# A change to a kernel

A Trainium2 kernel in Tile for eight cores. Each change is traced through the code before it is run; then its result is given, and at the end why.

## The inputs

From the reference program:

~~~python
kernel_name = 'mk_decoder_postln_d1_seqx_r8_868f24'
~~~

The reference program's inputs, by name, type and shape, before any split over the cores:

~~~text
x: bfloat16 [128, 64, 128]
ctx_1024: bfloat16 [128, 64, 128]
L0_attn_q_proj: bfloat16 [128, 128]
L0_attn_k_proj: bfloat16 [128, 128]
L0_attn_v_proj: bfloat16 [128, 128]
L0_attn_o_proj: bfloat16 [128, 128]
L0_xattn_W_Q: bfloat16 [16, 128, 8]
L0_xattn_W_K: bfloat16 [16, 128, 8]
L0_xattn_W_V: bfloat16 [16, 128, 8]
L0_xattn_g_w: bfloat16 [128, 128]
L0_xattn_g_b: bfloat16 [128]
L0_xattn_out_w: bfloat16 [128, 128]
L0_xattn_out_b: bfloat16 [128]
L0_ffn_expert_sel: bfloat16 [32, 128]
L0_ffn_keys: bfloat16 [32, 128, 64]
L0_ffn_values: bfloat16 [32, 64, 128]
~~~

## The kernel

This version passes the check below.

~~~python
import numpy as np
import ml_dtypes
from concourse import mybir
from concourse.kernels.custom_comms.mesh import tile_mesh_allgather_device
F32 = mybir.dt.float32
BF = mybir.dt.bfloat16
I32 = mybir.dt.int32
A = mybir.AluOpType
AF = mybir.ActivationFunctionType
X = mybir.AxisListType.X
NCORE = 8
NB = 16
S = 64
T = NB * S
H, HD, D = 16, 8, 128
NE, ES = 32, 64
GT = 512
NG = T // GT
TG = GT // 128
BIG = 1e30
SCALE = 1.0 / np.sqrt(8.0)
SAFE = 40.0
def input_shard_spec():
    ax = ("core_a", "core_b", "hbm")
    return {"x": (ax, None, None), "ctx_1024": (ax, None, None)}
def _consts():
    p = np.arange(128)
    head = p // 8
    ident = np.eye(128)
    cmat = np.eye(128) - 1.0 / 128
    blk16 = (head[:, None] == np.arange(16)[None, :]).astype(np.float64)
    bones8 = (head[:, None] == head[None, :]) / 8.0
    ones128 = np.full((128, 128), 1.0 / 128)
    msk4 = (head[:, None] % 4 == np.arange(4)[None, :]).astype(np.float64)
    dsel = np.zeros((128, 4, 32))
    for j in range(4):
        dsel[:, j, 8 * j : 8 * j + 8] = 1.0
    r = np.arange(64)
    lt = np.zeros((128, 128))
    lt[:64] = np.tile(np.where(r[None, :] > r[:, None], -BIG, 0.0), (1, 2))
    ln = np.zeros((128, 128))
    ln[:64] = np.tile(np.where(r[:, None] > r[None, :], -BIG, 0.0), (1, 2))
    i64 = np.zeros((128, 64))
    i64[:64] = np.eye(64)
    i64x2 = np.tile(np.eye(64), (2, 1))
    caus = (r[None, :] >= (p % 64)[:, None]).astype(np.float64)
    names = dict(ident=ident, cmat=cmat, blk16=blk16, bones8=bones8, ones128=ones128, msk4=msk4,
                 dsel=dsel.reshape(128, 128), lt=lt, ln=ln, i64=i64, i64x2=i64x2, caus=caus)
    off, cols, o = {}, [], 0
    for k, v in names.items():
        off[k] = (o, v.shape[1])
        cols.append(v)
        o += v.shape[1]
    cb = np.concatenate(cols, 1).astype(ml_dtypes.bfloat16)
    e = p % 8
    base = (np.arange(0, 8, 2, dtype=np.float32) + 0.4 * 8) / (1.4 * 8)
    power = np.arange(-32, 32, dtype=np.float32) / 512.0
    scale = base[None, :] ** power[:, None]
    inv = 1.0 / 10000.0 ** (np.arange(4, dtype=np.float32) / 4)
    ang = np.arange(64, dtype=np.float32)[:, None] * inv[None, :]
    gam = 1.0 - np.exp(np.linspace(np.log(1.0 / 32.0), np.log(1.0 / 512.0), 16)).astype(np.float32)
    n = np.arange(64)
    tabs = []
    for sgn in (1, -1):
        sc = scale[:, e // 2].T * 1.0 if sgn == 1 else 1.0 / scale[:, e // 2].T
        dec = gam[head][:, None].astype(np.float64) ** (sgn * n[None, :])
        tabs.append(np.cos(ang)[:, e // 2].T * sc * dec)
        tabs.append(np.sin(ang)[:, e // 2].T * sc * dec)
    cf = np.concatenate(tabs, 1).astype(np.float32)
    return cb, off, cf
def kernel(tc, ins, outs):
    nc = tc.nc
    cb_np, off, cf_np = _consts()
    cb_d = nc.inline_tensor(cb_np, name="constb")
    cf_d = nc.inline_tensor(cf_np, name="constf")
    x_d, c_d, out = ins["x"], ins["ctx_1024"], outs[0]
    with tc.sbuf_pool(name="per", bufs=1) as per:
        def tile(shape, dt, name):
            return per.tile(shape, dt, name=name)
        x_tok = tile([128, 8, 128], BF, "x_tok")
        c_tok = tile([128, 8, 128], BF, "c_tok")
        cb = tile([128, cb_np.shape[1]], BF, "cb")
        cf = tile([128, 4, 64], F32, "cf")
        nc.scalar.dma_start(out=cb[:], in_=cb_d[:, :])
        nc.sync.dma_start(out=x_tok[:], in_=x_d[:, :, :].flatten().rearrange("(t p d) -> p t d", p=128, d=128))
        wq, wk, wv, wo, wg, wow = (tile([128, 128], BF, f"w{i}") for i in range(6))
        for w, nm in ((wq, "L0_attn_q_proj"), (wk, "L0_attn_k_proj"), (wv, "L0_attn_v_proj"),
                      (wo, "L0_attn_o_proj"), (wg, "L0_xattn_g_w"), (wow, "L0_xattn_out_w")):
            nc.sync.dma_start(out=w[:], in_=ins[nm][:, :])
        nc.scalar.dma_start(out=c_tok[:], in_=c_d[:, :, :].flatten().rearrange("(t p d) -> p t d", p=128, d=128))
        nc.scalar.dma_start(out=cf[:], in_=cf_d[:, :].rearrange("p (a b) -> p a b", a=4))
        w2q, w2k, w2v = (tile([128, 16, 8], BF, f"w2{i}") for i in range(3))
        for w, nm in ((w2k, "L0_xattn_W_K"), (w2v, "L0_xattn_W_V"), (w2q, "L0_xattn_W_Q")):
            nc.gpsimd.dma_start(out=w[:], in_=ins[nm][:, :, :].rearrange("h d e -> d h e"))
        gb = tile([128, 1], BF, "gb")
        ob = tile([128, 1], BF, "ob")
        nc.gpsimd.dma_start(out=gb[:], in_=ins["L0_xattn_g_b"][:].unsqueeze(1))
        nc.gpsimd.dma_start(out=ob[:], in_=ins["L0_xattn_out_b"][:].unsqueeze(1))
        sel = tile([32, 128], BF, "sel")
        nc.sync.dma_start(out=sel[:], in_=ins["L0_ffn_expert_sel"][:, :])
        keys = tile([128, 32, 64], BF, "keys")
        nc.sync.dma_start(out=keys[:], in_=ins["L0_ffn_keys"][:, :, :].rearrange("e d f -> d e f"))
        vals = tile([128, 16, 128], BF, "vals")
        nc.sync.dma_start(out=vals[:], in_=ins["L0_ffn_values"][:, :, :].rearrange("e (a c) v -> (e a) c v", a=4))
        def C(k):
            o, n = off[k]
            return cb[:, o : o + n]
        ident, cmat, msk4 = C("ident"), C("cmat"), C("msk4")
        dsel = C("dsel").rearrange("p (j c) -> p j c", j=4)
        caus = C("caus")
        eps = tile([128, 1], F32, "eps")
        nc.vector.memset(eps[:], 1e-5)
        ones_row = tile([1, 512], BF, "ones_row")
        nc.vector.memset(ones_row[:], 1.0)
        mskf = tile([128, 4], F32, "mskf")
        nc.vector.tensor_copy(mskf[:], msk4)
        vexp1 = tile([128, 32, 4, 32], BF, "vexp1")
        vexp2 = tile([128, 32, 4, 32], BF, "vexp2")
        nc.gpsimd.memset(vexp1[:], 0.0)
        nc.gpsimd.memset(vexp2[:], 0.0)
        xT = [tile([128, GT], BF, f"xT{g}") for g in range(NG)]
        cT = [tile([128, GT], BF, f"cT{g}") for g in range(NG)]
        qT = tile([128, T], BF, "qT")
        kT = tile([128, T], BF, "kT")
        qexp = tile([128, 4, T], BF, "qexp")
        k2 = [tile([128, GT], BF, f"k2{g}") for g in range(NG)]
        k2exp = [tile([128, 4, GT], BF, f"k2exp{g}") for g in range(NG)]
        attnT = [tile([128, GT], BF, f"attnT{g}") for g in range(NG)]
        wT = {k: tile([128, 128], BF, f"wT_{k}") for k in ("q", "k", "v", "o", "g", "ow", "q2r", "k2r", "v2c")}
        obr = tile([1, 128], BF, "obr")
        selT = tile([128, 32], BF, "selT")
        flag = tile([1, 1], I32, "flag")
        with tc.psum_pool(name="ps0", bufs=1) as pp, tc.sbuf_pool(name="sb0", bufs=2) as sb:
            def ps(tag, bufs=2):
                return pp.tile([128, 512], F32, name=tag, tag=tag, bufs=bufs)
            mm = nc.tensor.matmul
            for g in range(NG):
                p = ps("mm", 4)
                for t in range(TG):
                    mm(p[:, t * 128 : (t + 1) * 128], x_tok[:, g * TG + t], ident, start=t == 0, stop=True, skip_group_check=True)
                nc.vector.tensor_copy(xT[g][:], p[:])
            pw = ps("w")
            for i, (k, w) in enumerate((("q", wq), ("k", wk), ("v", wv))):
                mm(pw[:, i * 128 : (i + 1) * 128], w[:], ident, start=i == 0, stop=True, skip_group_check=True)
            for i, k in enumerate(("q", "k", "v")):
                nc.scalar.copy(wT[k][:], pw[:, i * 128 : (i + 1) * 128])
            for g in range(NG):
                sl = slice(g * GT, (g + 1) * GT)
                p = ps("mm", 4)
                mm(p[:], wT["q"][:], xT[g][:], start=True, stop=True)
                nc.scalar.copy(qT[:, sl], p[:])
                p = ps("mm", 4)
                mm(p[:], wT["k"][:], xT[g][:], start=True, stop=True)
                nc.scalar.copy(kT[:, sl], p[:])
            qk = sb.tile([128, 2, 16], F32, name="qkm")
            nc.vector.tensor_reduce(qk[:, 0], qT[:].rearrange("p (b n) -> p b n", n=64), X, A.max, apply_absolute_value=True)
            nc.vector.tensor_reduce(qk[:, 1], kT[:].rearrange("p (b n) -> p b n", n=64), X, A.max, apply_absolute_value=True)
            prod = sb.tile([128, 16], F32, name="prod")
            nc.vector.tensor_tensor(prod[:], qk[:, 0], qk[:, 1], A.mult)
            blkf = sb.tile([128, 16], F32, name="blkf")
            nc.vector.tensor_copy(blkf[:], C("blk16"))
            pb = ps("w")
            mm(pb[:16, 0:16], blkf[:], prod[:], start=True, stop=True)
            badm = sb.tile([16, 1], F32, name="badm")
            nc.vector.tensor_reduce(badm[:], pb[:16, 0:16], X, A.max)
            badb = sb.tile([16, 1], BF, name="badb")
            nc.vector.tensor_single_scalar(badb[:], badm[:], SAFE / SCALE, A.is_le)
            ones16 = sb.tile([16, 1], BF, name="ones16")
            nc.vector.memset(ones16[:], 1.0)
            pb2 = ps("w")
            mm(pb2[:1, 0:1], badb[:], ones16[:], start=True, stop=True)
            nc.vector.tensor_single_scalar(flag[:], pb2[:1, 0:1], 15.5, A.is_ge)
            for j in range(4):
                nc.vector.tensor_scalar_mul(qexp[:, j], qT[:], mskf[:, j : j + 1])
            for g in range(NG):
                p = ps("mm", 4)
                for t in range(TG):
                    mm(p[:, t * 128 : (t + 1) * 128], xT[g][:, t * 128 : (t + 1) * 128], wT["v"][:], start=t == 0, stop=True, skip_group_check=True)
                put_vexp(nc, vexp1, g, p)
            pw = ps("w")
            mm(pw[:, 0:128], wo[:], cmat, start=True, stop=True, skip_group_check=True)
            mm(pw[:, 128:256], wow[:], cmat, start=False, stop=True, skip_group_check=True)
            mm(pw[:, 256:384], wg[:], ident, start=False, stop=True, skip_group_check=True)
            mm(pw[:, 384:416], sel[:], ident[0:32, 0:32], start=False, stop=True, skip_group_check=True)
            for i, k in enumerate(("o", "ow", "g")):
                nc.scalar.copy(wT[k][:], pw[:, i * 128 : (i + 1) * 128])
            nc.scalar.copy(selT[:], pw[:, 384:416])
            pw = ps("w")
            mm(pw[:1, 0:128], ob[:], cmat, start=True, stop=True)
            nc.scalar.copy(obr[:], pw[:1, 0:128])
            for k, w in (("q2r", w2q), ("k2r", w2k)):
                o = wT[k][:].rearrange("p (a two) -> p a two", two=2)
                i = w[:].rearrange("p h (a two) -> p (h a) two", two=2)
                nc.vector.tensor_scalar_mul(o[:, :, 0], i[:, :, 1], -1.0)
                nc.vector.tensor_copy(o[:, :, 1], i[:, :, 0])
            vs = sb.tile([128, 16], F32, name="vs")
            nc.vector.tensor_reduce(vs[:], w2v[:], X, A.add)
            nc.vector.tensor_scalar_mul(vs[:], vs[:], 0.125)
            nc.vector.tensor_tensor(wT["v2c"][:].rearrange("p (h e) -> p h e", e=8), w2v[:],
                                    vs[:].unsqueeze(2).broadcast_to([128, 16, 8]), A.subtract)
            for g in range(NG):
                p = ps("mm", 4)
                for t in range(TG):
                    mm(p[:, t * 128 : (t + 1) * 128], c_tok[:, g * TG + t], ident, start=t == 0, stop=True, skip_group_check=True)
                nc.scalar.copy(cT[g][:], p[:])
                pa, pr = ps("mm", 4), ps("mm", 4)
                mm(pa[:], w2k[:].rearrange("p h e -> p (h e)"), cT[g][:], start=True, stop=True)
                mm(pr[:], wT["k2r"][:], cT[g][:], start=True, stop=True)
                ka = sb.tile([128, GT], BF, name="ka")
                kr = sb.tile([128, GT], BF, name="kr")
                rot(nc, ka, pa, cf[:, 2])
                rot(nc, kr, pr, cf[:, 3])
                nc.vector.tensor_tensor(k2[g][:], ka[:], kr[:], A.add)
                for j in range(4):
                    nc.vector.tensor_scalar_mul(k2exp[g][:, j], k2[g][:], mskf[:, j : j + 1])
                p = ps("mm", 4)
                for t in range(TG):
                    mm(p[:, t * 128 : (t + 1) * 128], cT[g][:, t * 128 : (t + 1) * 128], wT["v2c"][:], start=t == 0, stop=True, skip_group_check=True)
                put_vexp(nc, vexp2, g, p)
        ok = nc.values_load(flag[0:1, 0:1], min_val=0, max_val=1, skip_runtime_bounds_check_because="is_ge yields 0 or 1")
        with tc.If(ok > 0) as cond:
            attention_fast(tc, nc, qexp, kT, vexp1, attnT, C, dsel)
        with cond.Else():
            attention_exact(tc, nc, qexp, kT, vexp1, attnT, C)
        every = tile([128, 8, 8 * 128], BF, "every")
        yo = tile([128, 8, 128], BF, "yo")
        with tc.psum_pool(name="ps2", bufs=1) as pp, tc.sbuf_pool(name="sb2", bufs=2) as sb:
            mm = nc.tensor.matmul
            def ps(tag, bufs):
                return pp.tile([128, 512], F32, name=tag, tag=tag, bufs=bufs)
            def norm(p, lhs, name, ebias):
                sq = sb.tile([128, GT], BF, name="sq")
                nc.scalar.activation(sq[:], p, AF.Square)
                pv = ps("st", 1)
                mm(pv[:, :GT], lhs, sq[:], start=True, stop=True)
                l = sb.tile([128, GT], F32, name="lnv")
                nc.scalar.activation(l[:], pv[:, :GT], AF.Ln, bias=ebias)
                r = sb.tile([128, GT], F32, name="rstd")
                nc.scalar.activation(r[:], l[:], AF.Exp, scale=-0.5)
                return r
            for g in range(NG):
                pz = ps("z", 1)
                mm(pz[:], wT["o"][:], attnT[g][:], start=True, stop=False)
                mm(pz[:], cmat, xT[g][:], start=False, stop=True)
                r = norm(pz[:], C("ones128"), "ln1", eps[:])
                y1 = sb.tile([128, GT], BF, name="y1")
                nc.vector.tensor_tensor(y1[:], pz[:], r[:], A.mult)
                pqr = pp.tile([128, 2, 512], F32, name="av", tag="av", bufs=1)
                pq, pr = pqr[:, 0], pqr[:, 1]
                mm(pq[:], w2q[:].rearrange("p h e -> p (h e)"), y1[:], start=True, stop=True)
                mm(pr[:], wT["q2r"][:], y1[:], start=True, stop=True)
                qa = sb.tile([128, GT], BF, name="qa")
                qr = sb.tile([128, GT], BF, name="qr")
                rot(nc, qa, pq, cf[:, 0])
                rot(nc, qr, pr, cf[:, 1])
                pg = ps("z", 1)
                mm(pg[:], wT["g"][:], y1[:], start=True, stop=True)
                hg = sb.tile([128, GT], BF, name="hg")
                nc.vector.tensor_scalar(hg[:], pg[:], gb[:], None, A.add)
                hc = sb.tile([128, GT], F32, name="hc")
                nc.vector.tensor_scalar_max(hc[:], hg[:], -44.0)
                u = sb.tile([128, GT], F32, name="u")
                nc.scalar.activation(u[:], hc[:], AF.Exp, scale=-1.0)
                nc.scalar.activation(u[:], u[:], AF.Ln, bias=1.0)
                sg = sb.tile([128, GT], BF, name="sg")
                nc.scalar.activation(sg[:], u[:], AF.Exp, scale=-1.0)
                wgt = sb.tile([128, GT], BF, name="wgt")
                nc.vector.tensor_tensor(wgt[:], hg[:], sg[:], A.mult)
                pret = pp.tile([128, 2, 512], F32, name="av", tag="av", bufs=1)
                for pair in range(TG // 2):
                    psc = pp.tile([128, 4, 512], F32, name="big", tag="big", bufs=1)
                    for tl in range(2):
                        for j in range(4):
                            for b in range(2):
                                for gg in range(4):
                                    c0 = (pair * 2 + tl) * 128 + b * 64
                                    o = psc[64 * b : 64 * b + 64, gg, (tl * 4 + j) * 64 : (tl * 4 + j + 1) * 64]
                                    rows = slice(32 * gg, 32 * gg + 32)
                                    lw = k2exp[g][rows, j, c0 : c0 + 64]
                                    mm(o, lw, qa[rows, c0 : c0 + 64], start=True, stop=False, tile_position=(32 * gg, 64 * b), skip_group_check=True)
                                    mm(o, lw, qr[rows, c0 : c0 + 64], start=False, stop=True, tile_position=(32 * gg, 64 * b), skip_group_check=True)
                    sim = sb.tile([128, 4, 512], BF, name="sim")
                    for gg in range(4):
                        nc.vector.tensor_tensor(sim[:, gg].rearrange("p (a n) -> p a n", n=64), psc[:, gg].rearrange("p (a n) -> p a n", n=64),
                                                caus.unsqueeze(1).broadcast_to([128, 8, 64]), A.mult)
                    for tl in range(2):
                        t = pair * 2 + tl
                        for j in range(4):
                            for b in range(2):
                                for gg in range(4):
                                    rows = slice(64 * b, 64 * b + 64)
                                    mm(pret[32 * gg : 32 * gg + 32, b, t * 64 : (t + 1) * 64],
                                       vexp2[rows, (g * TG + t) * 4 + gg, j], sim[rows, gg, (tl * 4 + j) * 64 : (tl * 4 + j + 1) * 64],
                                       start=j == 0, stop=j == 3, tile_position=(64 * b, 32 * gg), skip_group_check=True)
                ret = pret[:, :, 0 : GT // 2].rearrange("p b (t n) -> p t b n", n=64)
                sq = sb.tile([128, GT], BF, name="sq")
                nc.scalar.activation(sq[:].rearrange("p (t b n) -> p t b n", b=2, n=64), ret, AF.Square)
                pv = ps("st", 1)
                mm(pv[:], C("bones8"), sq[:], start=True, stop=True)
                l = sb.tile([128, GT], F32, name="lnv")
                nc.scalar.activation(l[:], pv[:], AF.Ln, bias=eps[:])
                r = sb.tile([128, GT], F32, name="rstd")
                nc.scalar.activation(r[:], l[:], AF.Exp, scale=-0.5)
                rn = sb.tile([128, GT], BF, name="rn")
                nc.vector.tensor_tensor(rn[:].rearrange("p (t b n) -> p t b n", b=2, n=64), ret,
                                        r[:].rearrange("p (t b n) -> p t b n", b=2, n=64), A.mult)
                wr = sb.tile([128, GT], BF, name="wr")
                nc.vector.tensor_tensor(wr[:], rn[:], wgt[:], A.mult)
                pz = ps("z", 1)
                mm(pz[:], wT["ow"][:], wr[:], start=True, stop=False)
                mm(pz[:], cmat, y1[:], start=False, stop=False)
                mm(pz[:], obr[:], ones_row[:, :GT], start=False, stop=True)
                r = norm(pz[:], C("ones128"), "ln2", eps[:])
                y2 = sb.tile([128, GT], BF, name="y2")
                nc.vector.tensor_tensor(y2[:], pz[:], r[:], A.mult)
                pl = ps("st", 1)
                for t in range(TG):
                    mm(pl[:, t * 32 : (t + 1) * 32], y2[:, t * 128 : (t + 1) * 128], selT[:], start=t == 0, stop=True, skip_group_check=True)
                lg = sb.tile([128, TG, 32], F32, name="lg")
                nc.vector.tensor_scalar_max(lg[:].rearrange("p t e -> p (t e)"), pl[:, : TG * 32], -80.0)
                gt_ = sb.tile([128, TG, 32], F32, name="gt")
                nc.scalar.activation(gt_[:], lg[:], AF.Exp, scale=-1.0)
                nc.vector.tensor_scalar_add(gt_[:], gt_[:], 1.0)
                nc.vector.reciprocal(gt_[:], gt_[:])
                m8 = sb.tile([128, TG, 8], F32, name="m8")
                gr = sb.tile([128, TG, 32], F32, name="gr")
                for t in range(TG):
                    nc.vector.max(m8[:, t], gt_[:, t])
                nc.vector.memset(m8[:, :, 4:8], -1.0)
                for t in range(TG):
                    nc.vector.match_replace(gr[:, t], m8[:, t], gt_[:, t], 0.0)
                gate = sb.tile([128, TG, 32, 4], BF, name="gate")
                nc.vector.tensor_tensor(gate[:], gt_[:].unsqueeze(3).broadcast_to([128, TG, 32, 4]),
                                        gr[:].unsqueeze(3).broadcast_to([128, TG, 32, 4]), A.subtract)
                pgb = ps("st", 1)
                for t in range(TG):
                    mm(pgb[:, t * 128 : (t + 1) * 128], gate[:, t].rearrange("p e r -> p (e r)"), ident, start=t == 0, stop=True, skip_group_check=True)
                gbc = sb.tile([128, GT], BF, name="gbc")
                nc.scalar.copy(gbc[:], pgb[:])
                po = ps("z", 1)
                for t in range(TG):
                    mm(po[:, t * 128 : (t + 1) * 128], y2[:, t * 128 : (t + 1) * 128], ident, start=t == 0, stop=False, skip_group_check=True)
                kf = keys[:].rearrange("p e f -> p (e f)").rearrange("p (m c) -> p m c", c=16)
                for c in range(16):
                    if c % 4 == 0:
                        ph4 = pp.tile([128, 4, 512], F32, name="big", tag="big", bufs=1)
                    ph = ph4[:, c % 4]
                    mm(ph[:], kf[:, :, c], y2[:], start=True, stop=True)
                    hh = sb.tile([128, GT], BF, name="hh", bufs=4)
                    if c % 3 == 0:
                        nc.vector.scalar_tensor_tensor(hh[:], ph[:], 0.0, gbc[:], A.max, A.mult)
                    else:
                        hr = sb.tile([128, GT], BF, name="hr", bufs=4)
                        nc.scalar.activation(hr[:], ph[:], AF.Relu)
                        (nc.vector if c % 3 == 1 else nc.gpsimd).tensor_tensor(hh[:], hr[:], gbc[:], A.mult)
                    for t in range(TG):
                        mm(po[:, t * 128 : (t + 1) * 128], hh[:, t * 128 : (t + 1) * 128], vals[:, c], start=False, stop=c == 15, skip_group_check=True)
                st = sb.tile([128, TG, 6], F32, name="bnst")
                mv = sb.tile([128, TG, 2], F32, name="mv")
                rs = sb.tile([128, TG], F32, name="rs3")
                for t in range(TG):
                    nc.vector.bn_stats(st[:, t], po[:, t * 128 : (t + 1) * 128])
                    nc.vector.bn_aggr(mv[:, t], st[:, t])
                nc.scalar.activation(rs[:], mv[:, :, 1], AF.Ln, bias=eps[:])
                nc.scalar.activation(rs[:], rs[:], AF.Exp, scale=-0.5)
                for t in range(TG):
                    nc.vector.tensor_scalar(yo[:, g * TG + t], po[:, t * 128 : (t + 1) * 128], mv[:, t, 0:1], rs[:, t : t + 1], A.subtract, A.mult)
        tile_mesh_allgather_device(tc, every[:], yo[:].rearrange("p t d -> p (t d)"), "R p f -> S p R f", replica_groups=[list(range(8))])
        nc.sync.dma_start(out=out[:, :, :].flatten().rearrange("(r t p d) -> p (r t) d", r=8, t=8, p=128),
                          in_=every[:].rearrange("p r (t d) -> p (r t) d", d=128))
def put_vexp(nc, vexp, g, p):
    base = vexp[:, g * TG * 4 : (g + 1) * TG * 4]
    src = p[:].rearrange("p (a j d) -> p a j d", j=4, d=8)
    for j in range(4):
        nc.scalar.copy(base[:, :, j, 8 * j : 8 * j + 8], src[:, :, j])
def rot(nc, out, p, tab):
    nc.vector.tensor_tensor(out[:].rearrange("p (b n) -> p b n", n=64), p[:].rearrange("p (b n) -> p b n", n=64),
                            tab.unsqueeze(1).broadcast_to([128, GT // 64, 64]), A.mult)
def attention_fast(tc, nc, qexp, kT, vexp1, attnT, C, dsel):
    mm = nc.tensor.matmul
    with tc.psum_pool(name="ps1", bufs=1) as pp, tc.sbuf_pool(name="sb1", bufs=2) as sb:
        for g in range(NG):
            pav = pp.tile([128, 2, 512], F32, name="pav", tag="pav", bufs=1)
            pden = pp.tile([128, 2, 512], F32, name="pden", tag="pden", bufs=1)
            for pair in range(TG // 2):
                psc = pp.tile([128, 4, 512], F32, name="psc", tag="psc", bufs=1)
                for gg in range(4):
                    mm(psc[:, gg], C("lt"), C("i64").unsqueeze(1).broadcast_to([128, 8, 64]), start=True, stop=False, skip_group_check=True)
                for tl in range(2):
                    for b in range(2):
                        for gg in range(4):
                            rows = slice(32 * gg, 32 * gg + 32)
                            c0 = g * GT + (pair * 2 + tl) * 128 + b * 64
                            mm(psc[64 * b : 64 * b + 64, gg, tl * 256 : (tl + 1) * 256], kT[rows, c0 : c0 + 64], qexp[rows, :, c0 : c0 + 64],
                               start=False, stop=True, tile_position=(32 * gg, 64 * b), skip_group_check=True)
                P = sb.tile([128, 4, 512], BF, name="P")
                for gg in range(4):
                    nc.scalar.activation(P[:, gg], psc[:, gg], AF.Exp, scale=SCALE)
                for tl in range(2):
                    t = pair * 2 + tl
                    for j in range(4):
                        for b in range(2):
                            for gg in range(4):
                                rows = slice(64 * b, 64 * b + 64)
                                rhs = P[rows, gg, (tl * 4 + j) * 64 : (tl * 4 + j + 1) * 64]
                                kw = dict(start=j == 0, stop=j == 3, tile_position=(64 * b, 32 * gg), skip_group_check=True)
                                mm(pav[32 * gg : 32 * gg + 32, b, t * 64 : (t + 1) * 64], vexp1[rows, (g * TG + t) * 4 + gg, j], rhs, **kw)
                                mm(pden[32 * gg : 32 * gg + 32, b, t * 64 : (t + 1) * 64], dsel[rows, j], rhs, **kw)
            l = sb.tile([128, 2, GT // 2], F32, name="lden")
            nc.scalar.activation(l[:], pden[:, :, : GT // 2], AF.Ln)
            r = sb.tile([128, 2, GT // 2], F32, name="rden")
            nc.scalar.activation(r[:], l[:], AF.Exp, scale=-1.0)
            nc.vector.tensor_tensor(attnT[g][:].rearrange("p (t b n) -> p t b n", b=2, n=64),
                                    pav[:, :, : GT // 2].rearrange("p b (t n) -> p t b n", n=64),
                                    r[:].rearrange("p b (t n) -> p t b n", n=64), A.mult)
def attention_exact(tc, nc, qexp, kT, vexp1, attnT, C):
    mm = nc.tensor.matmul
    with tc.psum_pool(name="ps1x", bufs=1) as pp, tc.sbuf_pool(name="sb1x", bufs=1) as sb:
        for t in range(8):
            psc = pp.tile([128, 4, 512], F32, name="pscx", tag="a")
            for gg in range(4):
                mm(psc[:, gg, 0:256], C("ln"), C("i64").unsqueeze(1).broadcast_to([128, 4, 64]), start=True, stop=False, skip_group_check=True)
            for b in range(2):
                for gg in range(4):
                    for j in range(4):
                        rows = slice(32 * gg, 32 * gg + 32)
                        c0 = t * 128 + b * 64
                        mm(psc[64 * b : 64 * b + 64, gg, j * 64 : (j + 1) * 64], qexp[rows, j, c0 : c0 + 64], kT[rows, c0 : c0 + 64],
                           start=False, stop=True, tile_position=(32 * gg, 64 * b), skip_group_check=True)
            sc = psc[:, :, 0:256].rearrange("p g (j s) -> p g j s", s=64)
            m = sb.tile([128, 4, 4], F32, name="mx")
            nc.vector.tensor_reduce(m[:], sc, X, A.max)
            P = sb.tile([128, 4, 4, 64], F32, name="Px")
            nc.vector.tensor_tensor(P[:], sc, m[:].unsqueeze(3).broadcast_to([128, 4, 4, 64]), A.subtract)
            nc.scalar.activation(P[:], P[:], AF.Exp, scale=SCALE)
            den = sb.tile([128, 4, 4], F32, name="denx")
            nc.vector.tensor_reduce(den[:], P[:], X, A.add)
            nc.vector.reciprocal(den[:], den[:])
            Pb = sb.tile([128, 4, 4, 64], BF, name="Pbx")
            nc.vector.tensor_tensor(Pb[:], P[:], den[:].unsqueeze(3).broadcast_to([128, 4, 4, 64]), A.mult)
            PT = sb.tile([128, 16, 64], BF, name="PTx")
            ppt = pp.tile([128, 2, 2, 512], F32, name="pptx", tag="b")
            for b in range(2):
                rows = slice(64 * b, 64 * b + 64)
                for h in range(16):
                    mm(ppt[rows, b, h // 8, (h % 8) * 64 : (h % 8 + 1) * 64], Pb[rows, h // 4, h % 4], C("i64x2")[rows],
                       start=True, stop=True, tile_position=(64 * b, 64 * b), skip_group_check=True)
                nc.vector.tensor_copy(PT[rows].rearrange("p (a h) n -> p a (h n)", a=2), ppt[rows, b])
            pav = pp.tile([128, 2, 512], F32, name="pavx", tag="a")
            for j in range(4):
                for b in range(2):
                    for gg in range(4):
                        rows = slice(64 * b, 64 * b + 64)
                        mm(pav[32 * gg : 32 * gg + 32, b, 0:64], vexp1[rows, t * 4 + gg, j], PT[rows, gg * 4 + j],
                           start=j == 0, stop=j == 3, tile_position=(64 * b, 32 * gg), skip_group_check=True)
            nc.vector.tensor_copy(attnT[t // TG][:, (t % TG) * 128 : (t % TG + 1) * 128].rearrange("p (b n) -> p b n", n=64), pav[:, :, 0:64])
~~~

## The check

Each version is built for the chip and then run in the instruction-level simulator with its race detector on. The run must end, and the outputs must be finite and agree with the reference within bounds. A version can fail by a data race, a semaphore race, a deadlock, NaN or inf, wrong values, a read of memory that it has not written, or a refusal by the build. The simulator fills memory that was never written with NaN and refuses most reads of bytes that still belong to an earlier tile. Tile gives a tile its slot at its first write; tiles of one tag take their slots in the order in which the code first writes them, while other ready work may be reordered; a deadlock over slots is found when the kernel is built.

## Change 1, to the kernel above

~~~diff
--- before.py
+++ after.py
@@ -152,24 +152,32 @@
                 p = ps("mm", 4)
                 mm(p[:], wT["k"][:], xT[g][:], start=True, stop=True)
                 nc.scalar.copy(kT[:, sl], p[:])
-            qk = sb.tile([128, 2, 16], F32, name="qkm")
-            nc.vector.tensor_reduce(qk[:, 0], qT[:].rearrange("p (b n) -> p b n", n=64), X, A.max, apply_absolute_value=True)
-            nc.vector.tensor_reduce(qk[:, 1], kT[:].rearrange("p (b n) -> p b n", n=64), X, A.max, apply_absolute_value=True)
-            prod = sb.tile([128, 16], F32, name="prod")
-            nc.vector.tensor_tensor(prod[:], qk[:, 0], qk[:, 1], A.mult)
-            blkf = sb.tile([128, 16], F32, name="blkf")
-            nc.vector.tensor_copy(blkf[:], C("blk16"))
-            pb = ps("w")
-            mm(pb[:16, 0:16], blkf[:], prod[:], start=True, stop=True)
-            badm = sb.tile([16, 1], F32, name="badm")
-            nc.vector.tensor_reduce(badm[:], pb[:16, 0:16], X, A.max)
-            badb = sb.tile([16, 1], BF, name="badb")
-            nc.vector.tensor_single_scalar(badb[:], badm[:], SAFE / SCALE, A.is_le)
-            ones16 = sb.tile([16, 1], BF, name="ones16")
+            pn = ps("w")
+            pk = ps("w")
+            for src, dst in ((qT, pn), (kT, pk)):
+                for g in range(NG):
+                    sl = slice(g * GT, (g + 1) * GT)
+                    sq = sb.tile([128, GT], BF, name="sqb", bufs=4)
+                    nc.vector.tensor_tensor(sq[:], src[:, sl], src[:, sl], A.mult)
+                    mm(dst[32 * g : 32 * g + 16, :], C("blk16"), sq[:], start=True, stop=True, tile_position=(0, 32 * g))
+            nqk = sb.tile([128, 2, 8], F32, name="nqk")
+            prod = sb.tile([128, 8], F32, name="prod")
+            bmax = sb.tile([128, 1], F32, name="bmax")
+            bok = sb.tile([128, 1], BF, name="bok")
+            pf = ps("mm", 4)
+            ones16 = sb.tile([128, 1], BF, name="ones16")
             nc.vector.memset(ones16[:], 1.0)
-            pb2 = ps("w")
-            mm(pb2[:1, 0:1], badb[:], ones16[:], start=True, stop=True)
-            nc.vector.tensor_single_scalar(flag[:], pb2[:1, 0:1], 15.5, A.is_ge)
+            for g in range(NG):
+                rows = slice(32 * g, 32 * g + 16)
+                for i, src in enumerate((pn, pk)):
+                    nc.vector.tensor_reduce(nqk[rows, i], src[rows, :].rearrange("p (b n) -> p b n", n=64), X, A.max)
+                nc.vector.tensor_tensor(prod[rows], nqk[rows, 0], nqk[rows, 1], A.mult)
+                nc.vector.tensor_reduce(bmax[rows], prod[rows], X, A.max)
+                nc.vector.tensor_single_scalar(bok[rows], bmax[rows], (SAFE / SCALE) ** 2, A.is_le)
+                mm(pf[:1, g : g + 1], bok[rows], ones16[rows], start=True, stop=True, tile_position=(32 * g, 0))
+            fsum = sb.tile([1, 1], F32, name="fsum")
+            nc.vector.tensor_reduce(fsum[:], pf[:1, 0:NG], X, A.add)
+            nc.vector.tensor_single_scalar(flag[:], fsum[:], 16.0 * NG - 0.5, A.is_ge)
             for j in range(4):
                 nc.vector.tensor_scalar_mul(qexp[:, j], qT[:], mskf[:, j : j + 1])
             for g in range(NG):
~~~

### Trace

1. Diff, hunk by hunk. There is a single hunk.
- Removed: `qk`, the old `prod`, `blkf`, `pb`, `badm`, `badb`, the [16,1] `ones16` and `pb2`, with their DVE reductions and two matmuls.
- Added: two PSUM tiles `pn` and `pk` on tag "w" (two slots), and four bf16 square tiles `sqb` (four slots).
- Added: four matmuls into `dst[32 * g : 32 * g + 16, :]` at column tiles 0 and 32.
- Added: small tiles `nqk`, `prod`, `bmax`, `bok` and `ones16` of 128 partitions, of which rows 0-15 and 32-47 are used.
- Added: `pf` on tag "mm" (four slots), and two matmuls into `pf[:1, g : g + 1]` with `tile_position=(32 * g, 0)`.
- Altered: `flag` comes from `fsum`, the sum of two columns, compared with `16.0 * NG - 0.5`.

2. Squares and norm matmuls. NG = 1024 // 512 = 2.
- Trip one is src = qT, g = 0: `sq` = qT[:, 0:512] squared, bf16 [128,512]. The matmul takes `C("blk16")` [128,16] as stationary and `sq` as moving, so the output is [16,512] fp32, which is 2 KiB and exactly one bank.
- The next trip, g = 1, writes pn[32:48]. The last trip is kT, g = 1, into pk[32:48].
- The stationary starts at partition 0 and the output at 32g, so tile position (0, 32g) agrees with both.
- Who writes qT and kT? The `nc.scalar.copy(qT[:, sl], p[:])` pair above does, in full, for both g. Tile tracks those reads.

3. Do the two `start=True` matmuls in one bank of `pn` damage each other? g = 0 touches quadrant 0 and g = 1 touches quadrant 1. The Trainium skill's PSUM page makes the zero region one bank by the quadrants written, so neither clears the other. It also lets different column tiles write disjoint partitions of one bank at once. Both use the full row span, so no pair of distinct row tiles exists here.

4. Slots of tag "w". The q/k/v `pw` takes slot 0 and `pn` takes slot 1. `pk` needs slot 0, freed by the three `nc.scalar.copy(wT[k][:], ...)`. Those copies need only `pw`. The next `pw` (for `wo`) waits for `pn` to be released by its two `tensor_reduce` reads, which need only the norm matmuls. No cycle arises. The pool holds 4 + 2 = 6 banks of 8, as before.

5. The `sqb` tag has four slots for four tiles, so nothing is reused. Growth is 4 KiB per partition. The persistent tiles come to roughly 80 KiB against about 208 KiB usable, so space closes.

6. DVE work per group.
- g = 0: rows 0:16. `nqk[0:16, 0]` is the max of pn[0:16] seen as [16,8,64], giving [16,8]; the same for pk.
- `prod[rows]` is [16,8], `bmax[rows]` is [16,1], `bok[rows]` is bf16 0 or 1.
- g = 1: rows 32:48, all operands starting in quadrant 1.
- `tensor_tensor` on nqk[rows, 0] and nqk[rows, 1] has both SBUF inputs in one quadrant, so the different-quadrant hang does not apply. Each tensor_reduce has one PSUM input, which is legal. The row ranges read are exactly those written.
- Rows 16-31 and 48-127 of `bok` are never written. Are they read? `bok[rows]` and `ones16[rows]` stop at 16 rows, so the contraction is over 16 partitions only. `ones16` is memset over all 128.

7. The arithmetic. Each `bok` entry is 1 when the product of the max squared norms of every block of that head is at most (SAFE/SCALE)^2. By Cauchy this bounds |q·k| by SAFE/SCALE, up to bf16 rounding of squares, and SAFE leaves wide room before exp overflows. Sixteen heads give 16 per group, 32 in all, against a threshold of 31.5. One bad head gives 31, hence flag 0 and the exact branch. The is_ge result stays within 0 and 1. Values close.

8. The `pf` matmuls.
- g = 0: `mm(pf[:1, 0:1], bok[0:16], ones16[0:16], ..., tile_position=(0, 0))`, K = 16, so row tile 0.
- g = 1: `mm(pf[:1, 1:2], bok[32:48], ones16[32:48], ..., tile_position=(32, 0))`, row tile 32.
- Both outputs lie on partition 0, columns 0 and 1 of one bank: same bank, same quadrant, two different row tiles.
- First question: does the second `start=True` lose column 0? It clears bits, not data, and nothing accumulates into column 0 afterwards, so column 0 keeps its value.
- Second question: what orders the two writes? The Trainium skill's PSUM page says different row tiles may not access one PSUM bank at the same time, that software must synchronise them, and that such writes raise a collision or give silently wrong sums.

9. Does something else order them? Tile gives two TensorE instructions on one bank queue order only, which is stated not to suffice across row tiles.
- Matmul 0 waits for `bok[0:16]`; matmul 1 waits for `bok[32:48]`.
- The DVE work between (two reductions, a multiply, a max, a compare) touches rows 32:48 and pn/pk, none of which matmul 0 writes. No DVE instruction of trip 1 waits for matmul 0 to finish, since `bok[32:48]` shares no byte with `bok[0:16]`.
- So if the PE is behind on other work, both waits can already be met and the two run back to back, in row groups that the array can execute concurrently.
- In the likely timing the DVE chain separates them, and the scheduler may slip a full-row V matmul between. No printed line guarantees either.

10. Compare the row-tiled matmuls elsewhere: `psc[..., gg, ...]` with `tile_position=(32 * gg, 64 * b)` gives each row tile its own bank, and `pret[..., b, ...]` likewise gives each 64*b its own bank. `pf` is the one place where two row tiles share a bank.

11. Remaining places. `fsum` reads `pf[:1, 0:NG]`, both columns written, one PSUM input, and Tile orders DVE after PE for that bank. The V-projection tiles follow `pf` on tag "mm" with four slots, and earlier holders are released by copies. `flag` keeps its name and its reader `values_load`.

12. Weighing. Shapes, slots, values and coverage close. One fault remains: the two `pf` matmuls from row tiles 0 and 32 into one bank and quadrant, ordered only by issue. It is possible rather than certain in time, and a detector that counts the DVE gap or a conservative dependency as ordering would let it through. The forecast is a PSUM bank conflict reported as a data race, with a pass as the main alternative.

Verdict before the run: it fails with a data race (chance of passing: 40 in 100).

### Result

The version failed with a data race.

~~~text
concourse.bass_interp.WorkerRaceCondition: Worker process crashed during simulation: 1 (exit code 1), 2 (exit code 1), 3 (exit code 1), 4 (exit code 1), 5 (exit code 1), 6 (exit code 1), 7 (exit code 1), 8 (exit code 1)
Worker 1 raised bass_rust.PsumBankConflict: PSUM bank conflict (core 0): PE WRITE(mm_223) and the earlier PE WRITE(mm_223) both use PSUM bank 2, partitions 0-31, and nothing orders them: the earlier instruction is PE instruction #50 and engine PE is only synchronized with PE instructions through #38. PSUM collision: two Tensor Engine matmuls from different row tiles (stationary operands at SBUF partitions 0 and 32, tiling mode 32x32) write the same PSUM bank quadrant (partitions 0-0 and 0-0) without ordering. The PE array runs different row tiles of one tiling mode concurrently; on trn2 this i [cut]
Prior Instruction I-231 :  PE Matmult out=[dt.float32@mm_223_set:[[512, 1], [1, 1]]] in=[dt.bfloat16@ones16_224_set:[[1, 16], [1, 1]], dt.bfloat16@bok_222_set:[[1, 16], [1, 1]]] start_tensor_calc=True stop_tensor_calc=True tile_size=(32, 32) tile_position=(0, 0) ldweights=False  layer=timed_kernel
Current Instruction I-237 :  PE Matmult out=[dt.float32@mm_223_set+1:[[512, 1], [1, 1]]] in=[dt.bfloat16@ones16_224_set+32:[[1, 16], [1, 1]], dt.bfloat16@bok_222_set+32:[[1, 16], [1, 1]]] start_tensor_calc=True stop_tensor_calc=True tile_size=(32, 32) tile_position=(32, 0) ldweights=False  update:S[PE_88]++1 layer=timed_kernel
Prior Instruction Traceback:
File "kernel.py", line 177, in kernel
mm(pf[:1, g : g + 1], bok[rows], ones16[rows], start=True, stop=True, tile_position=(32 * g, 0))
Current Instruction Traceback:
File "kernel.py", line 177, in tile_own_2
~~~

## Trying a fix

Steps 8 and 9 found this. I-231 and I-237 are the two `pf` matmuls, from partitions 0 and 32, both in bank 2. The earlier is PE instruction #50; PE is synchronized only through #38. The message is cut after "on trn2". One full-row matmul suffices.

~~~diff
--- before.py
+++ after.py
@@ -165,4 +165,5 @@
             bmax = sb.tile([128, 1], F32, name="bmax")
             bok = sb.tile([128, 1], BF, name="bok")
+            nc.vector.memset(bok[:], 0.0)
             pf = ps("mm", 4)
             ones16 = sb.tile([128, 1], BF, name="ones16")
@@ -175,8 +176,6 @@
                 nc.vector.tensor_reduce(bmax[rows], prod[rows], X, A.max)
                 nc.vector.tensor_single_scalar(bok[rows], bmax[rows], (SAFE / SCALE) ** 2, A.is_le)
-                mm(pf[:1, g : g + 1], bok[rows], ones16[rows], start=True, stop=True, tile_position=(32 * g, 0))
-            fsum = sb.tile([1, 1], F32, name="fsum")
-            nc.vector.tensor_reduce(fsum[:], pf[:1, 0:NG], X, A.add)
-            nc.vector.tensor_single_scalar(flag[:], fsum[:], 16.0 * NG - 0.5, A.is_ge)
+            mm(pf[:1, 0:1], bok[:], ones16[:], start=True, stop=True)
+            nc.vector.tensor_single_scalar(flag[:], pf[:1, 0:1], 16.0 * NG - 0.5, A.is_ge)
             for j in range(4):
                 nc.vector.tensor_scalar_mul(qexp[:, j], qT[:], mskf[:, j : j + 1])
~~~

A single matmul over 128 partitions writes `pf`, so no second row tile meets it. The memset makes unused rows of `bok` zero; the 32 written flags sum to 32 against 31.5. The `ob` matmul already has this shape, and `pb2` fed `flag` directly before. No slot or bank is added. What remains is a later fault that the first one hid, perhaps around the column-tiled norm writes or in values; that looks unlikely. Chance of passing: 90 in 100.

The patched version passed the check.

The run confirms that one full-row matmul in place of the two removes the conflict and that the values stay in bounds; the patched version was not run on a chip. The patch cures the fault. It gives up only the separate per-group counts in two columns, with `fsum`; the norm bound on squares stays. The printed code shows no other place to mend.

## Why change 1 failed

The Trainium skill's PSUM page has the rule: different row tiles may not access one bank at the same time, and software must order them. Tile leaves it to queue order. Before the change a single matmul into `pb2`, from partition 0, counted the heads, so no pair existed.

On a chip an overlap gives error 1004 or, at one or two columns as here, silently wrong sums. Whether these two would overlap was not run.

The trace in hindsight. The forecast was right. Steps 8 and 9 decided it, and the run settles step 12's doubt whether the DVE gap would count as ordering: it does not.

Step 10 holds. In `attention_exact`, which it does not list, `pavx` is [128, 2, 512] with b as the bank, and the transposes' `ppt` also separates b. The K=1 matmul `mm(pz[:], obr[:], ones_row[:, :GT], ...)` and the one on `sel[:]` with 32 rows share banks with full-row matmuls, but all of these start at partition 0, so they are no second case of two row starts in one bank. `psc` in both attention functions does hold two row starts in one bank: the full-row mask matmul on `C("lt")` or `C("ln")` starts at partition 0, and the score matmuls start at 32 * gg. A full-row matmul and a 32-row tile are not row tiles of one tiling mode, so this is not the reported case. The patched version, which leaves all of these as they are, passed.

Step 5's "roughly 80 KiB" holds: the printed persistent tiles sum to about 83 KiB. Step 6's "Each tensor_reduce has one PSUM input" is false for the one into `bmax`, which reads `prod` in SBUF; nothing turns on it.

To carry over. When a change places small matmuls by `tile_position`, check that matmuls from different row tiles of one tiling mode write different PSUM banks or quadrants, or that a wait on the earlier one's completion lies between them; intervening DVE work that does not depend on it orders nothing.
